# A change to a kernel

A Trainium2 kernel in raw Bass. Each change is traced through the code before it is run; then its result is given, and at the end why.

## The inputs

From the reference program:

~~~python
kernel_name = 'mk_gnn_resnorm_d2_gnn_r32_f093d8'
~~~

The reference program's inputs, by name, type and shape:

~~~text
x: float32 [50000, 128]
src: int32 [75000]
dst: int32 [75000]
L0_gnn_Wl0: float32 [128, 128]
L0_gnn_Wr0: float32 [128, 128]
L0_gnn_att0: float32 [128]
L0_gnn_b0: float32 [128]
L0_gnn_Wl1: float32 [128, 128]
L0_gnn_Wr1: float32 [128, 128]
L0_gnn_att1: float32 [128]
L0_gnn_b1: float32 [128]
L0_gnn_Wl2: float32 [128, 128]
L0_gnn_Wr2: float32 [128, 128]
L0_gnn_att2: float32 [128]
L0_gnn_b2: float32 [128]
L1_gnn_W1: float32 [128, 128]
L1_gnn_b1: float32 [128]
L1_gnn_WA: float32 [128, 128]
L1_gnn_WB: float32 [4, 128]
L1_gnn_W2: float32 [128, 256]
L1_gnn_b2: float32 [128]
~~~

## The kernel

This version passes the check below. Parts that the changes do not touch are left out, as marked.

~~~python
import concourse.bass as bass
from concourse import mybir
from contextlib import ExitStack
F32 = mybir.dt.float32
I32 = mybir.dt.int32
ALU = mybir.AluOpType
ACT = mybir.ActivationFunctionType
AX = mybir.AxisListType
P = 128
D = 128
N = 50000
E = 75000
MIX = 4
K = 8
COLS = -(-E // (P * 2 * K)) * 2 * K
CHUNKS = COLS // K
# ... lines 17 to 23 left out
TAIL = N - P * NJ
BIG = 1.0e30
SKIP = 65536.0
PAIRS = COLS // 2
KP = K // 2
# ... lines 29 to 32 left out
SLOPE = 0.2
class Chain:
    def __init__(self, eng, sem):
        self.eng, self.sem, self.n = eng, sem, 0
    def link(self, ins):
        self.n += 1
        ins.then_inc(self.sem, 1)
        self.eng.wait_ge(self.sem, self.n)
    def mark(self, ins):
        self.n += 1
        ins.then_inc(self.sem, 1)
        return self.n
    def after(self, n):
        if n is not None:
            self.eng.wait_ge(self.sem, n)
    def settle(self):
        self.eng.wait_ge(self.sem, self.n)
    def restart(self):
        self.eng.sem_inc(self.sem, 1)
# ... lines 52 to 54 left out
def run_bodies(eng, count, body):
    body(0, first=True, last=False)
    with eng.Fori(1, count - 1, 1) as i:
        body(i, first=False, last=False)
    body(count - 1, first=False, last=True)
def build(nc, t, out):
    ctx = ExitStack()
    with ctx:
        def sb(name, shape, dt=F32):
            return ctx.enter_context(nc.sbuf_tensor(name, shape, dt))
        def sem(name):
            return ctx.enter_context(nc.semaphore(name))
# ... lines 67 to 81 left out
        wbt = sb("wbt", [P, MIX])
        w2t = sb("w2t", [P, 2, D])
        b1_col = sb("b1_col", [P, 1])
        edge_dst = sb("edge_dst", [P, COLS + 2])
# ... lines 86 to 93 stand in the diff
        head = sb("head", [P, COLS])
        count = sb("count", [P, COLS + 1])
        inv_count = sb("inv_count", [P, COLS])
        first_node = sb("first_node", [P, 1], I32)
        own_row = sb("own_row", [P, 1], I32)
        fix_idx = sb("fix_idx", [P, 1], I32)
# ... lines 100 to 102 left out
        run_sum = sb("run_sum", [P, COLS + 1])
        wide = sb("wide", [P, COLS])
        with ExitStack() as scope:
            edge_in = scope.enter_context(nc.sbuf_tensor("edge_in", [P, COLS + 2], I32))
            src_in = scope.enter_context(nc.sbuf_tensor("src_in", [P, COLS], I32))
# ... lines 108 to 112 left out
            both, only, dst_diff, pair_dst = (scope.enter_context(nc.sbuf_tensor(name, [P, PAIRS], F32))
                                              for name in ("both", "only", "dst_diff", "pair_dst"))
# ... lines 115 to 129 left out
            with nc.Block() as block:
# ... lines 131 to 152 left out
                def _(act):
                    with nc.allow_non_contiguous_dma(reason="biases, a word for each partition"):
                        for l in range(3):
                            act.dma_start(wlr[:, l, 0:D], t[f"L0_gnn_Wl{l}"]).then_inc(weights_in, 16)
                            act.dma_start(wlr[:, l, D:2 * D], t[f"L0_gnn_Wr{l}"]).then_inc(weights_in, 16)
                            act.dma_start(att[:, l, :], t[f"L0_gnn_att{l}"].unsqueeze(0).broadcast_to([P, D])).then_inc(weights_in, 16)
                            act.dma_start(gat_bias[:, l:l + 1], t[f"L0_gnn_b{l}"].unsqueeze(1)).then_inc(weights_in, 16)
                        act.dma_start(b1_col[:, :], t["L1_gnn_b1"].unsqueeze(1)).then_inc(weights_in, 16)
                    act.dma_start(b2_rows[:, :], t["L0_gnn_b2"].unsqueeze(0).broadcast_to([P, D])).then_inc(weights_in, 16)
                    act.dma_start(ob_rows[:, :], t["L1_gnn_b2"].unsqueeze(0).broadcast_to([P, D])).then_inc(weights_in, 16)
# ... lines 163 to 187 left out
                def _(dve):
                    chain = Chain(dve, setup_chain)
                    dve.memset(edge_in[:, :], N).then_inc(padded, 1)
                    dve.memset(src_in[:, :], 0).then_inc(padded, 1)
# ... lines 192 to 203 stand in the diff
                    chain.link(dve.tensor_tensor(wide[:, :], here, after, ALU.is_equal))
                    chain.link(dve.scalar_tensor_tensor(scatter_idx[:, :], wide[:, :], SKIP, here, ALU.mult, ALU.add))
                    chain.link(dve.tensor_copy(first_dst[:, :], edge_dst[:, 1:2]))
                    chain.link(dve.tensor_scalar(wide[:, :], wide[:, :], -1.0, 1.0, ALU.mult, ALU.add))
                    chain.link(dve.scalar_tensor_tensor(head[:, :], here, first_dst[:, 0:1], wide[:, :], ALU.is_equal, ALU.mult))
                    chain.link(dve.tensor_reduce(small[:, 0:1], head[:, :], AX.X, ALU.add))
                    chain.link(dve.tensor_scalar(small[:, 1:2], small[:, 0:1], -SKIP, SKIP, ALU.mult, ALU.add))
                    chain.mark(dve.tensor_tensor(fix_idx[:, :], first_dst[:, :], small[:, 1:2], ALU.add))
                    chain.mark(dve.tensor_scalar(first_node[:, :], first_dst[:, :], float(N - 1), None, ALU.min))
                    def pairs(ap):
# ... lines 214 to 224 stand in the diff
                    dve.wait_ge(consts_made, 4)
                    chain.link(dve.tensor_reduce(small[:, 2:3], tri[:, :], AX.X, ALU.add))
                    chain.link(dve.tensor_scalar(small[:, 3:4], small[:, 2:3], 2.0, float(DUMP), ALU.mult, ALU.add))
# ... lines 228 to 233 stand in the diff
                    chain.link(dve.tensor_tensor(only[:, :], head_a, head_b, ALU.add))
                    chain.link(dve.tensor_scalar(both[:, :], both[:, :], -1.0, 1.0, ALU.mult, ALU.add))
                    chain.link(dve.tensor_tensor(only[:, :], only[:, :], both[:, :], ALU.mult))
                    chain.link(dve.tensor_scalar(dst_diff[:, :], pair_dst[:, :], -1.0, small[:, 4:5], ALU.mult, ALU.add))
                    chain.link(dve.tensor_tensor(dst_diff[:, :], dst_diff[:, :], only[:, :], ALU.mult))
                    chain.mark(dve.tensor_tensor(pair_idx[:, :], pair_dst[:, :], dst_diff[:, :], ALU.add))
                    chain.link(dve.tensor_reduce(small[:, 5:6], only[:, :], AX.X, ALU.add))
# ... lines 241 to 245 left out
                    chain.link(dve.tensor_tensor_scan(count[:, 1:COLS + 1], cont[:, :], wide[:, :], 0.0, ALU.mult, ALU.add))
                    chain.mark(dve.reciprocal(inv_count[:, :], count[:, 1:COLS + 1]))
# ... lines 248 to 272 left out
        with ExitStack() as scope:
            mixing_pass(nc, scope, hidden, agg_table,
                        dict(ident=ident, gather_idx=gather_idx, scatter_idx=scatter_idx, cont=cont,
# ... lines 276 to 280 left out
def gather(pool, dst, table, idx):
    return pool.indirect_dma_start(dst, None, table[:, :], bass.IndirectOffsetOnAxis(ap=idx, axis=0))
def scatter(pool, table, idx, rows):
    return pool.indirect_dma_start(table[:, :], bass.IndirectOffsetOnAxis(ap=idx, axis=0), rows, None,
                                   bounds_check=N - 1, oob_is_err=False)
def scatter_block(pool, table, idx, rows):
    return pool.indirect_dma_start(table[:, :], bass.IndirectOffsetOnAxis(ap=idx, axis=0), rows, None)
class GatSignals:
    def __init__(self, sem):
# ... lines 290 to 292 left out
        self.seed_projected = sem("seed_projected")
        self.idx_staged = sem("idx_staged")
        self.gathered = [sem(f"gathered{s}") for s in range(2)]
        self.turned = sem("turned")
# ... lines 297 to 303 stand in the diff
        self.part_ready = sem("part_ready")
        self.outs_ready = sem("outs_ready")
        self.scattered = sem("scattered")
        self.chain = sem("chain")
        self.pool_passed = sem("pool_passed")
        self.dve_passed = sem("dve_passed")
# ... lines 310 to 312 left out
        self.fix_pe = sem("fix_pe")
        self.fix_act = sem("fix_act")
def gat_layer(nc, scope, sg, l, table_in, table_out, w, att_rows, bias, c):
    def sb(name, shape, dt=F32):
        return scope.enter_context(nc.sbuf_tensor(f"g{l}_{name}", shape, dt))
    def ps(name):
        return scope.enter_context(nc.psum_tensor(f"g{l}_{name}", [P, 512], F32))
# ... lines 320 to 326 stand in the diff
    grown = sb("grown", [P, 2 * K])
    inv_sum = sb("inv_sum", [P, K])
    old_share = [sb(f"old_share{s}", [P, K]) for s in range(2)]
# ... lines 330 to 341 stand in the diff
    diag = sb("diag", [P, 2 * P])
    share = sb("share", [P, P + 1])
    share_t = sb("share_t", [P, P])
    fixed = sb("fixed", [P, D])
# ... lines 346 to 350 left out
    BODIES = CHUNKS // 2
    DONE, TURNS = l * CHUNKS, l * BODIES
    STAGED = l * (CHUNKS // 4 * 4 + 4)
    with nc.Block() as block:
        @block.gpsimd
        def _(pool):
            gather(pool, rows[1][:, 0, :], table_in, c["first_node"][:, 0:1]).then_inc(sg.seed_gathered, 16)
            pool.wait_ge(sg.idx_staged, STAGED + 1)
            scatter(pool, table_out, c["fix_idx"][:, 0:1], fixed[:, :]).then_inc(sg.fix_scattered, 16)
            def step(v):
                if v.live(0):
                    n, s, r = v.chunk(0), v.slot(0, 2), v.slot(0, 4)
                    if not isinstance(n, int) or n >= 2:
                        pool.wait_ge(sg.turned, (n + (DONE - 1)) * 2)
                    elif n == 1:
                        pool.wait_ge(sg.seed_turned, l + 1)
                    pool.wait_ge(sg.idx_staged, n + (STAGED + 1))
                    pool.sem_inc(sg.pool_passed, 1)
                if v.live(4):
                    pool.wait_ge(sg.outs_ready, v.chunk(4) + (DONE + 1))
                    pool.sem_inc(sg.pool_passed, 1)
                    if isinstance(v.chunk(4), int) and v.chunk(4) == 0:
                        pool.wait_ge(sg.fix_scattered, 16 * (2 * l + 1))
                for j in range(KP):
                    if v.live(4):
                        n, s = v.chunk(4), v.slot(4, 2)
                        if not (isinstance(n, int) and n == 0 and j == 0):
                            pool.wait_ge(sg.scattered, n * (16 * KP) + (DONE * KP + j) * 16)
                            pool.sem_inc(sg.pool_passed, 1)
                        scatter_block(pool, table_out, sidx[s][:, j:j + 1],
                                      blocks[s][:, j, :, :].rearrange("p a d -> p (a d)")).then_inc(sg.scattered, 16)
                    if v.live(0):
                        s, r = v.slot(0, 2), v.slot(0, 4)
                        for k in (2 * j, 2 * j + 1):
                            gather(pool, rows[s][:, k, :], table_in, gidx[r][:, k:k + 1]).then_inc(sg.gathered[s], 16)
            pipeline(pool, CHUNKS, 4, 4, 4, step)
            pool.wait_ge(sg.scattered, 16 * KP * (DONE + CHUNKS))
        @block.tensor
        def _(pe):
            pe.wait_ge(sg.seed_gathered, 16 * (l + 1))
            pe.transpose(ps_b[0][:, 0:P], rows[1][:, 0, :], c["ident"][:, :]).then_inc(sg.seed_turned, 1)
            pe.wait_ge(sg.seed_evacuated, l + 1)
            pe.matmul(ps_b[0][:, P:2 * P], rows_t[0][:, 0:P], w[:, D:2 * D], start=True, stop=True).then_inc(sg.seed_projected, 1)
            def body(i, first, last):
                for s in range(2):
                    n = i * 2 + s
                    at = n + DONE
                    pe.wait_ge(sg.gathered[s], (i + (TURNS + 1)) * (16 * K))
                    for h in range(2):
                        if not (first and s == 0):
                            pe.wait_ge(sg.evacuated, at * 2 - 1 + h)
                        for k in range(4):
                            ins = pe.transpose(ps_t[h][:, k * P:(k + 1) * P], rows[s][:, 4 * h + k, :], c["ident"][:, :])
                        ins.then_inc(sg.turned, 1)
                    for j in range(4):
                        if j % 2 == 0:
                            pe.wait_ge(sg.evacuated, at * 2 + 1 + j // 2)
                        if not (first and s == 0):
                            pe.wait_ge(sg.xlr_ready, at * 4 - 3 + j)
                        for k in range(2):
                            kk = (2 * j + k) % 4
                            ins = pe.matmul(ps_x[j][:, k * 2 * D:(k + 1) * 2 * D],
                                            rows_t[j // 2][:, kk * P:(kk + 1) * P], w, start=True, stop=True)
                        ins.then_inc(sg.projected, 1)
            run_bodies(pe, BODIES, body)
        @block.scalar
        def _(act):
            act.wait_ge(sg.seed_turned, l + 1)
            activate(act, rows_t[0][:, 0:P], ps_b[0][:, 0:P]).then_inc(sg.seed_evacuated, 1)
            def evacuate(n, s, full):
                for h in range(2):
                    act.wait_ge(sg.turned, (n + DONE) * 2 + 1 + h)
                    if full:
                        act.wait_ge(sg.projected, (n + DONE) * 4 - 2 + 2 * h)
                    elif h == 0:
                        act.wait_ge(sg.seed_projected, l + 1)
                    activate(act, rows_t[h][:, :], ps_t[h][:, :]).then_inc(sg.evacuated, 1)
                for j in range(4):
                    act.wait_ge(sg.projected, (n + DONE) * 4 + 1 + j)
                    act.activation(xlr[s][:, 2 * j:2 * j + 2, :], ps_x[j][:, :].rearrange("p (a b) -> p a b", a=2),
                                   ACT.Copy).then_inc(sg.xlr_ready, 1)
            evacuate(0, 0, False)
            def body(i, first, last):
                for s in range(2):
# ... lines 435 to 442 stand in the diff
                    act.activation(grown[:, :], drop[:, :], ACT.Exp).then_inc(sg.grown_ready, 1)
                    for k in range(K):
                        act.wait_ge(sg.share_ready, at + 1)
                        act.activation(part[:, k, :], xlr[s][:, k, 0:D], ACT.Copy,
                                       scale=new_share[:, k:k + 1]).then_inc(sg.part_ready, 1)
            run_bodies(act, BODIES, body)
        @block.vector
        def _(dve):
# ... lines 451 to 507 stand in the diff
                new_chunk, old_chunk = v.live(0), v.live(1)
# ... lines 509 to 602 stand in the diff
                done.clear()
            pipeline(dve, CHUNKS, 4, 1, 4, step, settle)
            dve.wait_ge(sg.outs_ready, DONE + CHUNKS)
    with nc.Block() as block:
# ... lines 607 to 614 left out
        def _(dve):
            chain = Chain(dve, sg.chain)
            own_max, own_sum, top, own_share, total, inv = (st[:, j:j + 1] for j in range(6))
            last_max, last_sum = c["run_max"][:, COLS:COLS + 1], c["run_sum"][:, COLS:COLS + 1]
            chain.mark(dve.tensor_scalar(diag[:, 0:P], c["ident"][:, :], last_max, None, ALU.mult))
            chain.settle()
# ... lines 621 to 623 left out
            chain.link(dve.tensor_tensor(c["wide"][:, :], c["run_sum"][:, 1:COLS + 1], c["head"][:, :], ALU.mult))
            chain.link(dve.tensor_reduce(own_sum, c["wide"][:, :], AX.X, ALU.add))
            dve.wait_ge(sg.fix_pe, 3 * l + 1)
            chain.link(dve.tensor_tensor(share[:, 0:P], ps_b[1][:, 0:P], c["take_pen"][:, :], ALU.add))
# ... lines 628 to 630 left out
            chain.settle()
            dve.tensor_scalar(share[:, 0:P], share[:, 0:P], top, None, ALU.subtract).then_inc(sg.fix_dve, 1)
            dve.wait_ge(sg.fix_act, l + 1)
            chain.mark(dve.tensor_tensor(share[:, 0:P], share[:, 0:P], ps_b[1][:, P:2 * P], ALU.mult))
# ... lines 635 to 638 left out
            chain.link(dve.reciprocal(inv, total))
            chain.link(dve.tensor_tensor(own_share, own_share, inv, ALU.mult))
            dve.tensor_scalar(share[:, 0:P], share[:, 0:P], inv, None, ALU.mult).then_inc(sg.fix_dve, 1)
            dve.wait_ge(sg.fix_pe, 3 * l + 2)
            dve.tensor_copy(share_t[:, :], ps_b[0][:, 0:P]).then_inc(sg.fix_dve, 1)
            dve.wait_ge(sg.fix_pe, 3 * l + 3)
            dve.wait_ge(sg.fix_gathered, 16 * (l + 1))
            dve.scalar_tensor_tensor(fixed[:, :], fixed[:, :], own_share, ps_b[1][:, 2 * P:3 * P],
# ... lines 647 to 652 left out
        @block.tensor
        def _(pe):
            pe.wait_ge(sg.fix_dve, 5 * l + 1)
            pe.matmul(ps_b[1][:, 0:2 * P], c["ones"][:, :], diag[:, :], start=True, stop=True).then_inc(sg.fix_pe, 1)
# ... lines 657 to 663 stand in the diff
    def chunk(self, lag):
        return self.i * self.unroll + (self.u - lag)
    def slot(self, lag, ring):
        return (self.u - lag) % ring
    def turn(self, lag, ring):
        return self.i * (self.unroll // ring) + (self.u - lag) // ring
    def live(self, lag):
        n = self.chunk(lag)
        return not isinstance(n, int) or 0 <= n < self.total
def pipeline(eng, total, unroll, lags, ring, step, after=None):
    first = -(-(lags + ring) // unroll)
    last = total // unroll
    def group(i, steps):
        for u in range(steps):
            step(Step(i, u, unroll, total))
        if after:
            after()
    for i in range(first):
        group(i, unroll)
    with eng.Fori(first, last, 1) as i:
        group(i, unroll)
    for v in range(last * unroll, total + lags, unroll):
        group(v // unroll, min(unroll, total + lags - v))
def wait(eng, sem, value):
    if not isinstance(value, int) or value > 0:
# ... lines 689 to 693 left out
def node_rows(table, n, store=False):
    if is_tail(n):
        lo = N - TAIL if store else N - P
# ... lines 697 to 700 left out
class RowNorm:
# ... lines 702 to 719 left out
    def squares(self, act, v, lag=0):
# ... lines 721 to 723 left out
        for j in range(k):
            ins = act.activation(self.sq[:, r, j, :], self.rows[r][:, j, :], ACT.Square,
                                 bias=self.neg_mean[r][:, j:j + 1], accum_out=self.sq_sum[r][:, j:j + 1])
        ins.then_inc(self.sq_ready, 1)
# ... lines 728 to 737 left out
    def normalise(self, dve, chain, v):
        n, r, k = v.chunk(2), v.slot(2, self.ring), node_cols(v.chunk(2))
        dve.wait_ge(self.rstd_ready, n + 1)
        for j in range(k):
            ins = dve.tensor_scalar(self.rows[r][:, j, :], self.rows[r][:, j, :], self.neg_mean[r][:, j:j + 1],
# ... lines 743 to 746 left out
        ins.then_inc(self.y_ready, 1)
def node_pass_hidden(nc, scope, x, gat_out, normed, hidden, c):
    def sb(name, shape, dt=F32):
        return scope.enter_context(nc.sbuf_tensor(f"nh_{name}", shape, dt))
    def ps(name):
        return scope.enter_context(nc.psum_tensor(f"nh_{name}", [P, 512], F32))
    def sem(name):
        return scope.enter_context(nc.semaphore(f"nh_{name}"))
    R = 8
# ... lines 756 to 763 left out
    ps_y, ps_h, ps_b = ([ps(f"{name}{s}") for s in range(2)] for name in ("ps_y", "ps_h", "ps_b"))
# ... lines 765 to 776 left out
    chain_sem = sem("chain")
    with nc.Block() as block:
# ... lines 779 to 800 left out
        def _(pool):
            pool.memset(norm.half[:, :], -0.5).then_inc(biased, 1)
            pool.wait_ge(biased, 1)
            def step(v):
                if v.live(0):
                    n, r, k = v.chunk(0), v.slot(0, L), node_cols(v.chunk(0))
                    pool.wait_ge(loaded[r], (v.turn(0, L) + 1) * 32)
# ... lines 808 to 814 left out
        def _(dve):
            chain = Chain(dve, chain_sem)
            def step(v):
                if v.live(0):
                    n, r, q, k = v.chunk(0), v.slot(0, R), v.slot(0, L), node_cols(v.chunk(0))
                    dve.wait_ge(biased, n + 2)
                    wait(dve, stored_y[r], v.turn(0, R) * 16)
# ... lines 822 to 831 left out
        def _(pe):
            def step(v):
                if v.live(3):
# ... lines 835 to 837 left out
                    for j in range(k):
                        ins = pe.transpose(ps_y[s][:, j * P:(j + 1) * P], y[r][:, j, :], c["ident"][:, :])
                    ins.then_inc(turned, 1)
# ... lines 841 to 845 left out
                if v.live(5):
# ... lines 847 to 849 left out
                    for j in range(k):
                        ins = pe.transpose(ps_b[s][:, j * P:(j + 1) * P], h_t[s][:, j * P:(j + 1) * P], c["ident"][:, :])
                    ins.then_inc(back, 1)
            pipeline(pe, total, L, 5, L, step)
        @block.scalar
        def _(act):
            def step(v):
# ... lines 857 to 868 left out
                if v.live(5):
                    n, r, s, k = v.chunk(5), v.slot(5, R), v.slot(5, 2), node_cols(v.chunk(5))
                    act.wait_ge(back, n + 1)
                    wait(act, stored_h[r], v.turn(5, R) * 16)
# ... lines 873 to 875 left out
def mixing_pass(nc, scope, hidden, agg_table, c):
    def sb(name, shape, dt=F32):
        return scope.enter_context(nc.sbuf_tensor(f"mx_{name}", shape, dt))
    def ps(name):
        return scope.enter_context(nc.psum_tensor(f"mx_{name}", [P, 512], F32))
    def sem(name):
        return scope.enter_context(nc.semaphore(f"mx_{name}"))
    R = 4
    K = KM
# ... lines 885 to 887 left out
    gidx = [sb(f"gidx{r}", [P, K], I32) for r in range(R)]
    sidx = [sb(f"sidx{r}", [P, K], I32) for r in range(R)]
# ... lines 890 to 907 left out
    ps_b = ps("ps_b")
    idx_staged = sem("idx_staged")
    gathered = [sem(f"gathered{r}") for r in range(R)]
# ... lines 911 to 921 left out
    mixed = sem("mixed")
    outs_ready = sem("outs_ready")
    scattered = [sem(f"scattered{r}") for r in range(R)]
    chain_sem = sem("chain")
    pool_passed = sem("pool_passed")
    fix_pe, fix_act, fix_dve, fix_scattered = sem("fix_pe"), sem("fix_act"), sem("fix_dve"), sem("fix_scattered")
    def heads(ap):
        return ap.rearrange("p (m d) -> p m d", m=MIX)
    with nc.Block() as block:
        @block.gpsimd
        def _(pool):
            def step(v):
                if v.live(0):
                    n, r = v.chunk(0), v.slot(0, R)
                    wait(pool, prod_ready, (n - (R - 1)) * K)
                    pool.wait_ge(idx_staged, n + 1)
                    pool.sem_inc(pool_passed, 1)
                    for k in range(K):
                        gather(pool, rows[r][:, k, :], hidden, gidx[r][:, k:k + 1]).then_inc(gathered[r], 16)
                if v.live(LATE):
                    n, r = v.chunk(LATE), v.slot(LATE, R)
                    pool.wait_ge(outs_ready, n + 1)
                    pool.sem_inc(pool_passed, 1)
                    for k in range(K):
                        scatter(pool, agg_table, sidx[r][:, k:k + 1], outs[r][:, k, :]).then_inc(scattered[r], 16)
            pipeline(pool, MCHUNKS, R, LATE, R, step)
            for r in range(R):
                pool.wait_ge(scattered[r], 16 * K * MCHUNKS // R)
        @block.tensor
        def _(pe):
            def step(v):
                if v.live(0):
                    n, r, s = v.chunk(0), v.slot(0, R), v.slot(0, 2)
                    pe.wait_ge(gathered[r], (v.turn(0, R) + 1) * (16 * K))
                    wait(pe, rows_t_ready, n - 1)
                    for k in range(K):
                        ins = pe.transpose(ps_t[s][:, k * P:(k + 1) * P], rows[r][:, k, :], c["ident"][:, :])
                    ins.then_inc(turned, 1)
# ... lines 960 to 964 left out
                if v.live(2):
# ... lines 966 to 968 left out
                    for k in range(K):
                        ins = pe.matmul(ps_m[s][:, k * MIX:(k + 1) * MIX], up_t[s][:, k * P:(k + 1) * P],
                                        c["wbt"][:, :], start=True, stop=True)
                    ins.then_inc(mix_done, 1)
                if v.live(3):
# ... lines 974 to 976 left out
                    for k in range(K):
                        ins = pe.matmul(ps_own[:, :], head_diag[s][:, k, :], agg[s][:, k, :],
# ... lines 979 to 982 left out
        def _(act):
            def step(v):
# ... lines 985 to 1007 left out
                if v.live(2):
                    n, s, r = v.chunk(2), v.slot(2, 2), v.slot(2, R)
                    act.wait_ge(mix_ready, n + 1)
                    for k in range(K):
                        wait(act, agg_ready, (n - 2) * K + (k + 1))
                        for m in range(MIX):
                            ins = act.activation(prod[s][:, k, m * D:(m + 1) * D], rows[r][:, k, :], ACT.Copy,
# ... lines 1015 to 1018 left out
        def _(dve):
# ... lines 1020 to 1023 left out
                dve.tensor_copy(gidx[n][:, :], c["gather_idx"][:, n * K:(n + 1) * K]).then_inc(idx_staged, 1)
            chain.settle()
            chain.restart()
            def prepare(v):
                n, s, r = v.chunk(2), v.slot(2, 2), v.slot(2, R)
                c0 = n * K
                now, new = bass.ds(c0, K), bass.ds(c0 + 1, K)
                dve.wait_ge(gathered[r], (v.turn(2, R) + 1) * (16 * K))
                dve.tensor_scalar(gidx[r][:, :], c["gather_idx"][:, bass.ds(c0 + R * K, K)], 0.0, None,
                                  ALU.add).then_inc(idx_staged, 1)
# ... lines 1034 to 1037 left out
                for m in range(MIX):
                    ins = dve.tensor_tensor_scan(mix_sum[:, m, new], c["cont"][:, now], mix[s][:, :, m],
# ... lines 1040 to 1048 left out
            def accumulate(v, k):
                n, s = v.chunk(2), v.slot(2, 2)
                prev = agg[1 - s][:, K - 1, :] if k == 0 else agg[s][:, k - 1, :]
# ... lines 1052 to 1054 left out
                dve.scalar_tensor_tensor(agg[s][:, k, :], prev, c["cont"][:, bass.ds(n * K + k, 1)], prod[s][:, k, :],
                                         ALU.mult, ALU.add).then_inc(agg_ready, 1)
            def contract(v, m):
# ... lines 1058 to 1063 left out
                for k in range(K):
                    if m == 0:
                        ins = dve.tensor_scalar(outs[r][:, k, :], act_agg[s][:, k, 0:D], mix_mean[s][:, k, 0:1],
                                                None, ALU.mult)
                    else:
                        ins = dve.scalar_tensor_tensor(outs[r][:, k, :], act_agg[s][:, k, m * D:(m + 1) * D],
# ... lines 1070 to 1120 left out
def node_pass_out(nc, scope, agg_table, hidden, normed, out, c):
    def sb(name, shape, dt=F32):
        return scope.enter_context(nc.sbuf_tensor(f"no_{name}", shape, dt))
    def ps(name):
        return scope.enter_context(nc.psum_tensor(f"no_{name}", [P, 512], F32))
    def sem(name):
        return scope.enter_context(nc.semaphore(f"no_{name}"))
    R = 4
# ... lines 1129 to 1144 left out
    chain_sem = sem("chain")
    with nc.Block() as block:
# ... lines 1147 to 1176 left out
        def _(pe):
            def step(v):
                if v.live(0):
                    n, r, s, k = v.chunk(0), v.slot(0, L), v.slot(0, 2), node_cols(v.chunk(0))
                    pe.wait_ge(loaded[r], (v.turn(0, L) + 1) * 48)
                    for a in range(2):
                        wait(pe, feat_ready, n * 2 - 3 + a)
                        for j in range(k):
                            ins = pe.transpose(ps_f[a][s][:, j * P:(j + 1) * P], parts[a][r][:, j, :], c["ident"][:, :])
                        ins.then_inc(turned, 1)
                if v.live(1):
# ... lines 1188 to 1190 left out
                    for j in range(k):
                        for a in range(2):
                            ins = pe.matmul(ps_o[s][:, j * P:(j + 1) * P], feat_t[a][s][:, j * P:(j + 1) * P],
# ... lines 1194 to 1243 left out
~~~

## The check

Each version is built for the chip and then run in the instruction-level simulator with its race detector on. The run must end, and the outputs must be finite and agree with the reference within bounds. A version can fail by a data race, a semaphore race, a deadlock, NaN or inf, wrong values, a read of memory that it has not written, or a refusal by the build. The simulator fills memory that was never written with NaN and refuses most reads of bytes that still belong to an earlier tile.

## Change 1, to the kernel above

~~~diff
--- before.py
+++ after.py
@@ -86,8 +86,8 @@
         gather_idx = sb("gather_idx", [P, COLS + 2 * K], I32)
         scatter_idx = sb("scatter_idx", [P, COLS], I32)
         pair_idx = sb("pair_idx", [P, PAIRS], I32)
-        pick = sb("pick", [P, 3, PAIRS], I32)
-        inherit = sb("inherit", [P, COLS], I32)
+        pick = sb("pick", [P, 3, PAIRS + 2 * KP], I32)
+        inherit = sb("inherit", [P, COLS + 2 * K], I32)
         cont = sb("cont", [P, COLS])
         pen = sb("pen", [P, COLS])
         mult = sb("mult", [P, COLS])
@@ -192,12 +192,14 @@
                     dve.memset(zeros[:, :], 0.0).then_inc(padded, 1)
                     dve.wait_ge(edges_in, 16 * 7)
                     chain.mark(dve.memset(gather_idx[:, COLS:COLS + 2 * K], 0))
+                    chain.mark(dve.memset(inherit[:, COLS:COLS + 2 * K], 0))
+                    chain.mark(dve.memset(pick[:, :, :], 0))
                     chain.mark(dve.memset(count[:, 0:1], 0.0))
                     chain.mark(dve.tensor_copy(gather_idx[:, 0:COLS], src_in[:, ::-1]))
                     chain.link(dve.tensor_copy(edge_dst[:, :], edge_in[:, ::-1]))
                     here, before, after = edge_dst[:, 1:COLS + 1], edge_dst[:, 0:COLS], edge_dst[:, 2:COLS + 2]
                     chain.link(dve.tensor_tensor(cont[:, :], here, before, ALU.is_equal))
-                    chain.mark(dve.tensor_copy(inherit[:, :], cont[:, :]))
+                    chain.mark(dve.tensor_copy(inherit[:, 0:COLS], cont[:, :]))
                     chain.link(dve.tensor_scalar(mult[:, :], cont[:, :], -1.0, 2.0, ALU.mult, ALU.add))
                     chain.link(dve.memset(cont[:, 0:1], 0.0))
                     chain.link(dve.tensor_scalar(pen[:, :], cont[:, :], 1.0, BIG, ALU.subtract, ALU.mult))
@@ -214,11 +216,10 @@
                         p2 = ap.rearrange("p (c t) -> p c t", t=2)
                         return p2[:, :, 0], p2[:, :, 1]
                     (end_a, end_b), (dst_a, dst_b), (head_a, head_b) = pairs(wide[:, :]), pairs(here), pairs(head[:, :])
-                    chain.mark(dve.tensor_copy(pick[:, 1, :], end_a))
-                    chain.mark(dve.tensor_copy(pick[:, 2, :], end_b))
                     chain.link(dve.tensor_tensor(both[:, :], end_a, end_b, ALU.mult))
-                    chain.mark(dve.tensor_scalar(pick[:, 0, :], both[:, :], -1.0, 1.0, ALU.mult, ALU.add))
+                    chain.mark(dve.tensor_scalar(pick[:, 0, KP:KP + PAIRS], both[:, :], -1.0, 1.0, ALU.mult, ALU.add))
                     chain.link(dve.tensor_tensor(only[:, :], end_a, both[:, :], ALU.subtract))
+                    chain.mark(dve.tensor_copy(pick[:, 1, KP:KP + PAIRS], only[:, :]))
                     chain.link(dve.tensor_tensor(dst_diff[:, :], dst_a, dst_b, ALU.subtract))
                     chain.link(dve.tensor_tensor(dst_diff[:, :], dst_diff[:, :], only[:, :], ALU.mult))
                     chain.link(dve.tensor_tensor(pair_dst[:, :], dst_b, dst_diff[:, :], ALU.add))
@@ -228,6 +229,7 @@
                     chain.link(dve.tensor_scalar(small[:, 4:5], small[:, 2:3], 2.0, float(ALONE), ALU.mult, ALU.add))
                     chain.link(dve.tensor_tensor(only[:, :], only[:, :], end_b, ALU.add))
                     chain.link(dve.tensor_scalar(only[:, :], only[:, :], -1.0, 1.0, ALU.mult, ALU.add))
+                    chain.mark(dve.tensor_copy(pick[:, 2, KP:KP + PAIRS], only[:, :]))
                     chain.link(dve.tensor_scalar(dst_diff[:, :], pair_dst[:, :], -1.0, small[:, 3:4], ALU.mult, ALU.add))
                     chain.link(dve.tensor_tensor(dst_diff[:, :], dst_diff[:, :], only[:, :], ALU.mult))
                     chain.link(dve.tensor_tensor(pair_dst[:, :], pair_dst[:, :], dst_diff[:, :], ALU.add))
@@ -297,7 +299,7 @@
         self.evacuated = sem("evacuated")
         self.projected = sem("projected")
         self.xlr_ready = sem("xlr_ready")
-        self.summed = sem("summed")
+        self.xr_taken = sem("xr_taken")
         self.drop_ready = sem("drop_ready")
         self.grown_ready = sem("grown_ready")
         self.share_ready = sem("share_ready")
@@ -320,7 +322,6 @@
     rows = [sb(f"rows{s}", [P, K, D]) for s in range(2)]
     rows_t = [sb(f"rows_t{h}", [P, 4 * P]) for h in range(2)]
     xlr = [sb(f"xlr{s}", [P, K, 2 * D]) for s in range(2)]
-    xr_kept = sb("xr_kept", [P, D])
     mixed = sb("mixed", [P, K, D])
     score = sb("score", [P, K])
     drop = sb("drop", [P, 2 * K])
@@ -330,12 +331,12 @@
     new_share = sb("new_share", [P, K])
     tmp = sb("tmp", [P, K])
     part = sb("part", [P, K, D])
-    second = sb("second", [P, KP, D])
+    carry = sb("carry", [P, D])
     blocks = [sb(f"blocks{s}", [P, KP, 2, D]) for s in range(2)]
     gidx = [sb(f"gidx{r}", [P, K], I32) for r in range(4)]
     sidx = [sb(f"sidx{s}", [P, KP], I32) for s in range(2)]
-    picked = sb("picked", [P, 3, KP], I32)
-    mask = sb("mask", [P, K], I32)
+    picked = sb("picked", [P, 3, 4 * KP], I32)
+    mask = sb("mask", [P, 4 * K], I32)
     ps_t = [ps(f"ps_t{h}") for h in range(2)]
     ps_x = [ps(f"ps_x{j}") for j in range(4)]
     ps_b = [ps(f"ps_b{j}") for j in range(2)]
@@ -435,8 +436,8 @@
                     n = i * 2 + s
                     at = n + DONE
                     if not (last and s == 1):
+                        act.wait_ge(sg.xr_taken, at + 1)
                         if not (first and s == 0):
-                            act.wait_ge(sg.summed, at)
                             act.wait_ge(sg.part_ready, at * K)
                         evacuate(n + 1, 1 - s, True)
                     act.wait_ge(sg.drop_ready, at + 1)
@@ -451,57 +452,68 @@
             chain = Chain(dve, sg.chain)
             chain.mark(dve.memset(c["run_max"][:, 0:1], -BIG))
             chain.mark(dve.memset(c["run_sum"][:, 0:1], 0.0))
-            chain.mark(dve.memset(second[:, KP - 1, :], 0.0))
+            chain.mark(dve.memset(carry[:, :], 0.0))
             chain.mark(dve.memset(blocks[1][:, KP - 1, 0, :], 0.0))
             chain.link(dve.memset(fixed[:, :], 0.0))
             for r in range(4):
                 dve.tensor_copy(gidx[r][:, :], c["gather_idx"][:, r * K:(r + 1) * K]).then_inc(sg.idx_staged, 1)
             dve.wait_ge(sg.seed_projected, l + 1)
-            chain.mark(dve.tensor_copy(xr_kept[:, :], ps_b[0][:, P:2 * P]))
+            chain.mark(dve.tensor_copy(xlr[1][:, K - 1, D:2 * D], ps_b[0][:, P:2 * P]))
             chain.settle()
             chain.restart()
             run_max, run_sum = c["run_max"], c["run_sum"]
             done = {}
             def inherit_xr(v, k):
                 s = v.slot(0, 2)
-                prev = xr_kept[:, :] if k == 0 else xlr[s][:, k - 1, D:2 * D]
-                chain.after(done.get("xr"))
-                done["xr"] = chain.mark(dve.copy_predicated(xlr[s][:, k, D:2 * D],
-                                                            mask[:, k:k + 1].broadcast_to([P, D]), prev))
+                prev = xlr[1 - s][:, K - 1, D:2 * D] if k == 0 else xlr[s][:, k - 1, D:2 * D]
+                if k == 1:
+                    dve.wait_ge(sg.xr_taken, v.chunk(0) + (DONE + 1))
+                    dve.sem_inc(sg.dve_passed, 1)
+                elif k > 1:
+                    chain.after(done["xr"])
+                m = v.u * K + k
+                ins = dve.copy_predicated(xlr[s][:, k, D:2 * D], mask[:, m:m + 1].broadcast_to([P, D]), prev)
+                if k == 0:
+                    ins.then_inc(sg.xr_taken, 1)
+                else:
+                    done["xr"] = chain.mark(ins)
             def state(v, k):
                 n, s, j = v.chunk(1), v.slot(1, 2), k // 2
-                if k % 2 == 0:
-                    prev, to = second[:, (j - 1) % KP, :], blocks[s][:, j, 1, :]
-                else:
-                    prev, to = blocks[s][:, j, 1, :], second[:, j, :]
+                def place(k):
+                    return carry[:, :] if k in (-1, K - 1) else blocks[s][:, k // 2, 1 - k % 2, :]
                 dve.wait_ge(sg.part_ready, n * K + (DONE * K + k + 1))
                 chain.after(done.get("state"))
-                done["state"] = chain.mark(dve.scalar_tensor_tensor(to, prev, old_share[s][:, k:k + 1], part[:, k, :],
-                                                                    ALU.mult, ALU.add))
-            def choose(v, j, part_of):
-                if not v.live(1):
-                    return
-                s = v.slot(1, 2)
-                low, high = blocks[s][:, j, 0, :], blocks[s][:, j, 1, :]
-                kept = blocks[1 - s][:, KP - 1, 0, :] if j == 0 else blocks[s][:, j - 1, 0, :]
-                def where(row):
-                    return picked[:, row, j:j + 1].broadcast_to([P, D])
-                if part_of == 0:
-                    chain.after(done.get("low"))
-                    done["copied"] = chain.mark(dve.tensor_copy(low, kept))
-                elif part_of == 1:
-                    chain.after(done["copied"])
-                    done["first"] = chain.mark(dve.copy_predicated(low, where(1), high))
-                elif part_of == 2:
-                    chain.after(done["first"])
-                    done["high"] = chain.mark(dve.copy_predicated(high, where(0), kept))
-                else:
-                    chain.after(done["first"])
-                    if j == KP - 1:
-                        chain.after(done["high"])
-                    ins = dve.copy_predicated(low, where(2), second[:, j, :])
-                    if j < KP - 1:
-                        done["low"] = chain.mark(ins)
+                done["state"] = chain.mark(dve.scalar_tensor_tensor(place(k), place(k - 1), old_share[s][:, k:k + 1],
+                                                                    part[:, k, :], ALU.mult, ALU.add))
+            def chosen(v, row, lo, hi):
+                at = v.u * KP
+                return picked[:, row, at + lo:at + hi].unsqueeze(2).broadcast_to([P, hi - lo, D])
+            def place_last(v):
+                if v.live(1):
+                    chain.after(done["state"])
+                    done["last"] = chain.mark(dve.tensor_copy(blocks[v.slot(1, 2)][:, KP - 1, 0, :], carry[:, :]))
+            def take_first(v):
+                if v.live(1):
+                    b = blocks[v.slot(1, 2)]
+                    chain.after(done["last"])
+                    done["first"] = chain.mark(dve.copy_predicated(b[:, :, 0, :], chosen(v, 1, 0, KP), b[:, :, 1, :]))
+            def take_kept(v, j):
+                if v.live(1):
+                    s = v.slot(1, 2)
+                    kept = blocks[1 - s][:, KP - 1, 0:1, :] if j == 0 else blocks[s][:, j - 1, 0:1, :]
+                    chain.after(done["first"] if j == 0 else done["kept"])
+                    done["kept"] = chain.mark(dve.copy_predicated(blocks[s][:, j, 0:1, :], chosen(v, 2, j, j + 1), kept))
+            def pair_up(v, lo, hi):
+                if v.live(1):
+                    s = v.slot(1, 2)
+                    kept = blocks[1 - s][:, KP - 1:KP, 0, :] if lo == 0 else blocks[s][:, lo - 1:hi - 1, 0, :]
+                    if lo == 0:
+                        chain.after(done["first"])
+                    else:
+                        chain.settle()
+                    ins = dve.copy_predicated(blocks[s][:, lo:hi, 1, :], chosen(v, 0, lo, hi), kept)
+                    if hi < KP:
+                        chain.mark(ins)
                     else:
                         ins.then_inc(sg.outs_ready, 1)
             def step(v):
@@ -509,94 +521,75 @@
                 n, s = v.chunk(0), v.slot(0, 2)
                 at = n + DONE
                 now, new = bass.ds(n * K, K), bass.ds(n * K + 1, K)
-                if new_chunk:
-                    dve.wait_ge(sg.gathered[s], (v.turn(0, 2) + (TURNS + 1)) * (16 * K))
-                    if not isinstance(n, int) or n < CHUNKS // 4 * 4:
-                        dve.tensor_scalar(gidx[v.slot(0, 4)][:, :], c["gather_idx"][:, bass.ds((n + 4) * K, K)], 0.0, None,
-                                          ALU.add).then_inc(sg.idx_staged, 1)
-                    chain.after(done.get("xr"))
-                    done["mask"] = chain.mark(dve.tensor_copy(mask[:, :], c["inherit"][:, now]))
                 if old_chunk:
                     m, q = v.chunk(1), v.slot(1, 2)
-                    if not isinstance(m, int) or m >= 2:
-                        dve.wait_ge(sg.scattered, (m + (DONE - 1)) * (16 * KP))
                     if not isinstance(m, int) or m >= 1:
                         dve.wait_ge(sg.outs_ready, m + DONE)
-                    chain.mark(dve.tensor_scalar(sidx[q][:, :], c["pair_idx"][:, bass.ds(m * KP, KP)], 0.0, None, ALU.add))
-                    done["picked"] = chain.mark(dve.tensor_copy(picked[:, :, :], c["pick"][:, :, bass.ds(m * KP, KP)]))
+                if v.u == 0:
+                    chain.mark(dve.tensor_scalar(mask[:, :], c["inherit"][:, bass.ds(n * K, 4 * K)], 0, None, ALU.add))
+                    chain.link(dve.tensor_scalar(picked[:, :, :], c["pick"][:, :, bass.ds(n * KP, 4 * KP)], 0, None, ALU.add))
                 if new_chunk:
                     dve.wait_ge(sg.xlr_ready, at * 4 + 4)
-                    chain.after(done["mask"])
                     dve.sem_inc(sg.dve_passed, 1)
                 for k in range(K):
                     if new_chunk:
                         inherit_xr(v, k)
                     if old_chunk:
+                        if k == 0 and (not isinstance(m, int) or m >= 2):
+                            dve.wait_ge(sg.scattered, (m + (DONE - 1)) * (16 * KP))
                         state(v, k)
                 if old_chunk:
-                    chain.after(done["state"])
+                    chain.mark(dve.tensor_scalar(sidx[q][:, :], c["pair_idx"][:, bass.ds(m * KP, KP)], 0.0, None, ALU.add))
+                place_last(v)
                 if new_chunk:
                     chain.after(done["xr"])
-                    done["kept"] = chain.mark(dve.tensor_copy(xr_kept[:, :], xlr[s][:, K - 1, D:2 * D]))
-                choose(v, 0, 0)
+                    summed = chain.mark(dve.tensor_tensor(mixed[:, :, :], xlr[s][:, :, 0:D], xlr[s][:, :, D:2 * D], ALU.add))
+                take_first(v)
                 if new_chunk:
-                    chain.after(done["kept"])
-                    dve.tensor_tensor(mixed[:, :, :], xlr[s][:, :, 0:D], xlr[s][:, :, D:2 * D], ALU.add).then_inc(sg.summed, 1)
-                choose(v, 0, 1)
-                if new_chunk:
-                    dve.wait_ge(sg.summed, at + 1)
-                    chain.mark(dve.scalar_tensor_tensor(mixed[:, :, :], mixed[:, :, :], SLOPE, mixed[:, :, :], ALU.mult, ALU.max))
-                    leaky = chain.n
-                choose(v, 0, 2)
+                    chain.after(summed)
+                    leaky = chain.mark(dve.scalar_tensor_tensor(mixed[:, :, :], mixed[:, :, :], SLOPE, mixed[:, :, :],
+                                                                ALU.mult, ALU.max))
+                take_kept(v, 0)
                 if new_chunk:
                     chain.after(leaky)
                     weighted = chain.mark(dve.tensor_tensor(mixed[:, :, :], mixed[:, :, :],
                                                             att_rows.unsqueeze(1).broadcast_to([P, K, D]), ALU.mult))
-                choose(v, 0, 3)
+                pair_up(v, 0, 1)
                 if new_chunk:
                     chain.after(weighted)
                     scored = chain.mark(dve.tensor_reduce(score[:, :], mixed[:, :, :], AX.X, ALU.add))
-                choose(v, 1, 0)
+                take_kept(v, 1)
                 if new_chunk:
                     if not isinstance(n, int) or n >= 1:
                         dve.wait_ge(sg.share_ready, at)
                     chain.after(scored)
                     top = chain.mark(dve.tensor_tensor_scan(run_max[:, new], c["pen"][:, now], score[:, :],
                                                             run_max[:, bass.ds(n * K, 1)], ALU.add, ALU.max))
-                choose(v, 1, 1)
+                take_kept(v, 2)
                 if new_chunk:
                     chain.after(top)
                     chain.mark(dve.tensor_tensor(drop[:, K:2 * K], score[:, :], run_max[:, new], ALU.subtract))
                     sunk = chain.mark(dve.tensor_tensor(tmp[:, :], run_max[:, now], c["pen"][:, now], ALU.add))
-                choose(v, 1, 2)
+                take_kept(v, 3)
                 if new_chunk:
                     chain.after(sunk)
                     dve.tensor_tensor(drop[:, 0:K], tmp[:, :], run_max[:, new], ALU.subtract).then_inc(sg.drop_ready, 1)
-                choose(v, 1, 3)
-                for part_of in range(3):
-                    choose(v, 2, part_of)
+                pair_up(v, 1, KP)
                 if new_chunk:
                     dve.wait_ge(sg.grown_ready, at + 1)
                     fresh = chain.mark(dve.tensor_tensor(grown[:, K:2 * K], grown[:, K:2 * K], c["mult"][:, now], ALU.mult))
-                choose(v, 2, 3)
-                if new_chunk:
+                    if not isinstance(n, int) or n < CHUNKS // 4 * 4:
+                        dve.wait_ge(sg.gathered[s], (v.turn(0, 2) + (TURNS + 1)) * (16 * K))
+                        dve.tensor_scalar(gidx[v.slot(0, 4)][:, :], c["gather_idx"][:, bass.ds((n + 4) * K, K)], 0.0, None,
+                                          ALU.add).then_inc(sg.idx_staged, 1)
                     chain.after(fresh)
                     total = chain.mark(dve.tensor_tensor_scan(run_sum[:, new], grown[:, 0:K], grown[:, K:2 * K],
                                                               run_sum[:, bass.ds(n * K, 1)], ALU.mult, ALU.add))
-                choose(v, 3, 0)
-                if new_chunk:
+                    chain.mark(dve.tensor_tensor(tmp[:, :], grown[:, 0:K], run_sum[:, now], ALU.mult))
                     chain.after(total)
-                    inverse = chain.mark(dve.reciprocal(inv_sum[:, :], run_sum[:, new]))
-                    carried = chain.mark(dve.tensor_tensor(tmp[:, :], grown[:, 0:K], run_sum[:, now], ALU.mult))
-                choose(v, 3, 1)
-                if new_chunk:
-                    chain.after(carried)
+                    chain.link(dve.reciprocal(inv_sum[:, :], run_sum[:, new]))
+                    dve.tensor_tensor(new_share[:, :], grown[:, K:2 * K], inv_sum[:, :], ALU.mult).then_inc(sg.share_ready, 1)
                     chain.mark(dve.tensor_tensor(old_share[s][:, :], tmp[:, :], inv_sum[:, :], ALU.mult))
-                choose(v, 3, 2)
-                if new_chunk:
-                    chain.settle()
-                    dve.tensor_tensor(new_share[:, :], grown[:, K:2 * K], inv_sum[:, :], ALU.mult).then_inc(sg.share_ready, 1)
-                choose(v, 3, 3)
             def settle():
                 chain.settle()
                 chain.restart()
@@ -657,7 +650,7 @@
             pe.wait_ge(sg.fix_dve, 5 * l + 3)
             pe.transpose(ps_b[0][:, 0:P], share[:, 0:P], c["ident"][:, :]).then_inc(sg.fix_pe, 1)
             pe.wait_ge(sg.fix_dve, 5 * l + 4)
-            pe.matmul(ps_b[1][:, 2 * P:3 * P], share_t[:, :], second[:, KP - 1, :], start=True, stop=True).then_inc(sg.fix_pe, 1)
+            pe.matmul(ps_b[1][:, 2 * P:3 * P], share_t[:, :], carry[:, :], start=True, stop=True).then_inc(sg.fix_pe, 1)
 class Step:
     def __init__(self, i, u, unroll, total):
         self.i, self.u, self.unroll, self.total = i, u, unroll, total
~~~

### Trace

1. The hunks, in order.
 - Setup buffers: `pick` widens to `[P, 3, PAIRS + 2 * KP]`, `inherit` to `[P, COLS + 2 * K]`.
 - Setup code: two memsets are added; pick row 1 becomes "only the first", row 2 "neither", all shifted by KP.
 - `GatSignals`: `summed` is replaced by `xr_taken`.
 - Layer buffers: `xr_kept` and `second` go, `carry` comes; `picked` and `mask` hold four chunks.
 - ACT: the wait on `summed` becomes `xr_taken, at + 1`.
 - DVE helpers: `inherit_xr` and `state` are rewritten; `choose` becomes `place_last`, `take_first`, `take_kept`, `pair_up`.
 - DVE step: mask/picked loads, the `scattered` and `gathered` waits, `sidx`, `gidx` staging, and the tail that computes `run_sum`, `tmp`, `inv_sum` and the shares all move.
 - Fix matmul: reads `carry`.

2. Sizes. 128*2*8 = 2048, and ceil(75000/2048) = 37, so COLS = 592, CHUNKS = 74, PAIRS = 296, KP = 4. The DVE pipeline runs groups 0 and 1 unrolled, then Fori 2 to 17, then group 18 with min(4, 75-72) = 3 steps. The last mask load is `inherit` 576..607, width 608. The last picked load is `pick` 288..303, width 304. Both fit, and the memsets cover the extra columns. For the old chunk n-1, picked column u*KP is pick column (n0+u)*KP = KP + (n-1)*KP, which holds pair (n-1)*KP. At chunk 74, u = 2, that is pick columns 296..299, pairs 292..295. The shift is right.

3. Setup values. `only` is end_a - both when row 1 is copied. Row 2 is copied after `only` has become 1 - (end_a - both + end_b), that is, neither. Row 0 is 1 - both. Each source is settled by a `link` before the copy, and links follow before each source is rewritten. The pick memset is a mark, but the `link` on `edge_dst` waits for a higher count before any row is written. Closed.

4. Do the new selections give the old result? Even k goes to the high half, odd k to the low half, and k = 7 to `carry`, copied by `place_last`. `take_first` puts high into low for only-a, `take_kept` puts the previous low there for neither, and end_b keeps the second state. High becomes the previous low where not both. This equals the old choice. Shapes are [P,4,D], [P,1,D] and [P,3,D] on all three operands. `pair_up(v, 0, 1)` overwrites high[0] after `done["first"]`; `pair_up(v, 1, KP)` settles first, then increments `outs_ready`. The initial `carry` and `blocks[1][:, KP - 1, 0, :]` are memset and linked.

5. May `picked` be reloaded at u = 0 while the last `pair_up` of the previous group reads it? That instruction signals only `outs_ready`. At n = 4, m = 3 the step first runs `dve.wait_ge(sg.outs_ready, m + DONE)`, value DONE+3, reached when chunk 2 is finished, which is the previous step. Mask reads are in the chain or `xr_taken`, both waited. Closed.

6. Does losing `summed` let ACT overwrite xlr[1-s] early? ACT now waits `xr_taken, at + 1`, incremented by the k = 0 copy of chunk n. Before that copy DVE has passed `chain.after(summed)` of chunk n-1, and the copy itself is the last reader of `xlr[1 - s][:, K - 1, D:2 * D]`. At chunk 0 this is the seed, written and settled. k = 1 waits `xr_taken` at n+DONE+1; k > 1 waits on the chain. Closed. No cycle appears: the k = 0 copy needs only `xlr_ready` of chunk n, evacuated a body earlier.

7. Scatter reuse. `state(v, 0)` follows `scattered >= (m + DONE - 1) * 64`, covering chunks up to m-2, before any write of blocks[m%2]; `sidx` is later still. Blocks[1-s][3, low] is only rewritten by the next chunk's `place_last`. Closed.

8. Late staging of gidx. The write of chunk n+4's indices follows `gathered[s]` for chunk n, so the readers of that slot are done. Pool's step n+4 needs it; DVE step n itself needs scatters of chunk n-3, made in pool step n+1, whose indices were staged in DVE step n-3. No circular wait.

9. The tail of the step. The lines are:
 `total = chain.mark(dve.tensor_tensor_scan(run_sum[:, new], ...))`
 `chain.mark(dve.tensor_tensor(tmp[:, :], grown[:, 0:K], run_sum[:, now], ALU.mult))`
 `chain.after(total)`
 Does the multiply read what the scan writes? `now` is `bass.ds(n * K, K)` and `new` is `bass.ds(n * K + 1, K)`. At chunk 0 the scan writes columns 1..8 and the multiply reads 0..7, so 1..7 are shared. At chunk 10 they are 81..88 and 80..87, and at chunk 73, 585..592 and 584..591.

10. Is there any wait between the two? The last one before the scan is `chain.after(fresh)`, which predates it. The wait for `total` stands after the multiply and guards only the reciprocal. `mark` increments and does not wait. In the removed code `chain.after(total)` came before both the reciprocal and the multiply, so the moved line lost its ordering.

11. Could queue order on DVE suffice? The Trainium skill's page "VectorE: DVE Perf Modes" states that the drain does not make a same-engine read-after-write safe and that a semaphore is needed. The two instructions are adjacent, so no intervening DVE instruction separates them either. The read is therefore unordered with the write on every chunk.

12. Other tail accesses. `tmp` itself is free, since its reader feeding `drop_ready` finished before `grown_ready`. The link on the reciprocal also settles `tmp` before `old_share` is formed. `new_share` is rewritten after all `part_ready` counts of the previous chunk. The fix matmul's `carry` is in a later block. The scalar `0` written as an integer in two `tensor_scalar` calls is a small build question that no printed line decides.

13. Weighing. The index arithmetic, selection logic and `xr_taken` handshake hold. The unguarded read of `run_sum[:, now]` right behind the scan is certain, first met in chunk 0 of layer 0 before any output exists. Possible wrong values would only follow from it. The forecast is a data race on `run_sum`.

Verdict before the run: it fails with a data race (chance of passing: 4 in 100).

### Result

The version failed with a data race.

~~~text
RaceCondition: Single-core race (core 0)
READ(run_sum) without proper synchronization with prior op WRITE(run_sum) which is DVE instruction #91, but this READ is only synchronized with DVE instructions through #89.
Prior Instruction I-1504 : DVE TensorScalarPtr wait:S[gat_chain]>=17 out=[dt.float32@run_sum_set+1:[[593, 128], [1, 8]]] in=[dt.float32@g0_grown_set:[[16, 128], [1, 8]], dt.float32@run_sum_set:[[593, 128], [1, 1]], dt.float32@g0_grown_set+8:[[16, 128], [1, 8]]] op0=AluOpType.mult reverse0=False op1=AluOpType.add reverse1=False apply_transpose=False is_tensor_scalar_addr=False is_scalar_tensor_tensor=True is_tensor_tensor_scan=True negate_second_output=False  update:S[gat_chain]++1
Current Instruction I-1505 : DVE TensorTensor out=[dt.float32@g0_tmp_set:[[8, 128], [1, 8]]] in=[dt.float32@g0_grown_set:[[16, 128], [1, 8]], dt.float32@run_sum_set:[[593, 128], [1, 8]]] op=AluOpType.mult  update:S[gat_chain]++1
~~~

## Trying a fix

Step 9 and step 10 found it: READ I-1505 is the multiply on `run_sum[:, now]`, and WRITE I-1504 (#91) is the scan, with synchronization only through #89. The wait for `total` must precede the multiply. Step 12 overlooked a second gap: `old_share` is marked after `share_ready`, so the next `state(v, 0)` can read it unwaited.

~~~diff
--- before.py
+++ after.py
@@ -586,9 +586,9 @@
                     total = chain.mark(dve.tensor_tensor_scan(run_sum[:, new], grown[:, 0:K], grown[:, K:2 * K],
                                                               run_sum[:, bass.ds(n * K, 1)], ALU.mult, ALU.add))
+                    chain.after(total)
                     chain.mark(dve.tensor_tensor(tmp[:, :], grown[:, 0:K], run_sum[:, now], ALU.mult))
-                    chain.after(total)
                     chain.link(dve.reciprocal(inv_sum[:, :], run_sum[:, new]))
+                    chain.link(dve.tensor_tensor(old_share[s][:, :], tmp[:, :], inv_sum[:, :], ALU.mult))
                     dve.tensor_tensor(new_share[:, :], grown[:, K:2 * K], inv_sum[:, :], ALU.mult).then_inc(sg.share_ready, 1)
-                    chain.mark(dve.tensor_tensor(old_share[s][:, :], tmp[:, :], inv_sum[:, :], ALU.mult))
             def settle():
                 chain.settle()
~~~

The scan is now complete before either reader of `run_sum` starts. The link on `old_share` completes it before `share_ready` can rise, so every later `state` finds it written, including `state(v, 0)` inside a group. The number of chain increments is unchanged, and both new waits concern DVE instructions already issued, so neither can deadlock. The remaining risk is another race in the moved `xr_taken`, `gathered` or `scattered` handshakes that the first fault hid. Chance of passing: 84 in 100.

The patched version passed the check.

The run confirms that the patched tail passes the simulator and its race detector; it was not run on a chip. The patch cures the fault. Its `old_share` half was not tested alone, and no run reported that read. It gives up a little of the change: `new_share` again waits for `old_share`, which it does not need. A wait in `state(v, 0)` for the `old_share` write is another place to mend.

## Why change 1 failed

The rule is a same-engine read after write: by the Trainium skill the DVE's own per-op drain does not make it safe, so on DVE it needs a semaphore wait or an explicit drain between the two instructions. Before the change, `chain.after(total)` stood ahead of both readers of the scan's output.

The second read falls under the same rule. Before the change, `chain.settle()` covered the `old_share` write.

A chip is likely harmed too. The skill's VectorE page measures stale reads when the next DVE op reads the tail of what was just written, and here seven of the eight columns read are fresh.

The trace in hindsight. Steps 9 to 11 decided it, with the right cause, columns and chunk.

Step 7 is false in "only rewritten by the next chunk's `place_last`": `take_first` and `take_kept(v, 3)` write that block too. Step 6 is false in "evacuated a body earlier": `evacuate(n + 1, ...)` runs in ACT's turn for the chunk before, which for odd chunks is the same body.

Step 12 missed a second race: at u = 1 to 3, `state(v, 0)` waits on nothing that covers the `old_share` write. The failing run stopped before that read, so this rests on the code.

The build accepted the integer `0` scalars, which settles step 12's doubt.

To carry over. When a chained DVE tail is reordered, check for each moved read that the wait on its producer still stands before it, overlapping slices such as `now` and `new` included. Check also that values read in the next step are still covered by a wait, either there or before the signal on which that step waits.
